# First version of a two-phase raw-Bass attention block: group norm and split-precision QKV projection, then a software-pipelined streaming softmax over eight head pairs

A Trainium2 kernel in raw Bass, reviewed for correctness before it was run.

## The reference

~~~python
import numpy as np
import jax
import jax.numpy as jnp
def _softmax(x, axis=-1):
    return jax.nn.softmax(x, axis=axis)
def _gelu(x):
    return jax.nn.gelu(x, approximate=True)
def _silu(x):
    return jax.nn.silu(x)
def _sigmoid(x):
    return jax.nn.sigmoid(x)
def _layernorm(x, axis=-1, eps=1e-5):
    m = jnp.mean(x, axis=axis, keepdims=True)
    v = jnp.var(x, axis=axis, keepdims=True)
    return (x - m) / jnp.sqrt(v + eps)
def _scatter_add(tgt, idx, src, axis=0):
    return tgt.at[idx].add(src)
def _segment_sum(src, seg, n):
    return jax.ops.segment_sum(src, seg, n)
kernel_name = 'mk_conv_preact_d1_conv_nchw512_483e7f'
def setup_inputs(seed: int = 0):
    np.random.seed(seed)
    _w = jnp.asarray
    def _rec_inputs():
        import jax
        import jax.numpy as jnp
        _gk = jax.random.key(seed)
        x = -0.0006322 + 1.001 * jax.random.normal(jax.random.fold_in(_gk, 1), (2, 512, 53, 53), jnp.float32)
        return x
    x = _rec_inputs()
    def _L0_conv_setup():
        import jax, jax.numpy as jnp
        import numpy as np
        B, C, H, W = (2, 512, 53, 53)
        N_HEADS = 8
        D_HEAD = C // N_HEADS
        key = jax.random.key(seed)
        k1, k2, k3, k4 = jax.random.split(key, 4)
        scale = D_HEAD ** (-0.5)
        return {'x': jax.random.normal(k1, (B, C, H, W), dtype=jnp.float32), 'w_in': jax.random.normal(k2, (3 * C, C), dtype=jnp.float32) * 0.02, 'pos_h': jax.random.normal(k3, (H, D_HEAD), dtype=jnp.float32) * scale, 'pos_w': jax.random.normal(k4, (W, D_HEAD), dtype=jnp.float32) * scale}
    _L0_conv_all = _L0_conv_setup()
    _L0_conv_in = {k: v for k, v in _L0_conv_all.items() if k in ('w_in', 'pos_h', 'pos_w', )}
    del _L0_conv_all
    return {
        "x": x,
        "L0_conv_w_in": _L0_conv_in["w_in"],
        "L0_conv_pos_h": _L0_conv_in["pos_h"],
        "L0_conv_pos_w": _L0_conv_in["pos_w"],
    }
def reference(x, L0_conv_w_in, L0_conv_pos_h, L0_conv_pos_w):
    import jax
    import jax.numpy as jnp
    def _L0_conv_ref(x, w_in, pos_h, pos_w):
        import jax, jax.numpy as jnp
        import numpy as np
        B, C, H, W = (2, 512, 53, 53)
        N_HEADS = 8
        D_HEAD = C // N_HEADS
        b, c, h, w = x.shape
        n, d = (N_HEADS, c // N_HEADS)
        hw = h * w
        qkv = jnp.einsum('bchw,oc->bohw', x, w_in)
        q, k, v = jnp.split(qkv, 3, axis=1)
        def to_heads(t):
            return t.reshape(b, n, d, hw).transpose(0, 1, 3, 2)
        q, k, v = (to_heads(q), to_heads(k), to_heads(v))
        scale = jnp.sqrt(jnp.asarray(d, dtype=x.dtype))
        sim = jnp.einsum('bhid,bhjd->bhij', q, k) * scale
        emb = (pos_h[:, None, :] + pos_w[None, :, :]).reshape(hw, d)
        sim = sim + jnp.einsum('bhid,jd->bhij', q, emb) * d ** (-0.5)
        attn = jax.nn.softmax(sim, axis=-1)
        out = jnp.einsum('bhij,bhjd->bhid', attn, v)
        return out.transpose(0, 1, 3, 2).reshape(b, c, h, w)
    def _gn(v, G=32, eps=1e-5):
        B_, C_, H_, W_ = v.shape
        g = v.reshape(B_, G, C_ // G, H_, W_)
        m = jnp.mean(g, axis=(2, 3, 4), keepdims=True)
        s = jnp.var(g, axis=(2, 3, 4), keepdims=True)
        return ((g - m) / jnp.sqrt(s + eps)).reshape(v.shape)
    def _ln_c(v, eps=1e-6):
        m = jnp.mean(v, axis=1, keepdims=True)
        s = jnp.var(v, axis=1, keepdims=True)
        return (v - m) / jnp.sqrt(s + eps)
    def _ln_t(v, eps=1e-5):
        m = jnp.mean(v, axis=-1, keepdims=True)
        s = jnp.var(v, axis=-1, keepdims=True)
        return (v - m) / jnp.sqrt(s + eps)
    def _to_tokens(v):
        B_, C_, H_, W_ = v.shape
        return v.reshape(B_, C_, H_ * W_).transpose(0, 2, 1)
    def _from_tokens(t, like):
        B_, C_, H_, W_ = like.shape
        return t.transpose(0, 2, 1).reshape(B_, C_, H_, W_)
    x = x + _L0_conv_ref(_gn(x), L0_conv_w_in, L0_conv_pos_h, L0_conv_pos_w)
    return x
_drawn_inputs = setup_inputs
def setup_inputs(seed=0):
    import zlib
    import numpy as np
    out = dict(_drawn_inputs(seed))
    spreads = {}
    factors = {'L0_conv_pos_h': 8.0, 'L0_conv_pos_w': 8.0}
    for name, (base, spread) in spreads.items():
        noise = np.random.default_rng([zlib.crc32(name.encode()), seed]).standard_normal(out[name].shape)
        drawn = base * np.exp(spread * noise) if base else spread * noise
        out[name] = jnp.asarray(drawn.astype(out[name].dtype))
    for name, factor in factors.items():
        out[name] = (out[name] * factor).astype(out[name].dtype)
    return out
~~~

## The kernel

A first version; none has passed the check yet.

The kernel computes group norm, QKV projection, eight-head attention with a positional term, and the residual add for a (2, 512, 53, 53) input. Every large matmul runs in float32r on hi/lo splits to keep near-fp32 accuracy. The positional embedding is folded into the keys, and the negated row maximum enters the score matmul as an extra contraction row. In the second phase each head pair is 132 steps of 940 queries by 128 keys. Scores, exp, rounding, PV, row maxima for later tiles and the output epilogue are interleaved across the five engines with hand-counted semaphores.

~~~python
import concourse.bass as bass
from concourse import mybir
from contextlib import ExitStack
import numpy as np
B, C, H, W = 2, 512, 53, 53
HEADS = 8
D = C // HEADS
T = H * W
P = 128
CB = C // P
PAIRS = B * CB
GROUP = C // 32
GN_EPS = 1e-5
KT = -(-T // P)
TP = KT * P
LAST_KEYS = T - (KT - 1) * P
UNITS = 3
QH = 470
QB = 2 * QH
TQ = UNITS * QB
MAX_CHUNKS = -(-T // QH)
CHUNKS_A_STEP = MAX_CHUNKS // 3
LEAD = 27
LAG = 3
XC = 256
NXC = TP // XC
VT = XC // P
F32 = mybir.dt.float32
F32R = mybir.dt.float32r
ALU = mybir.AluOpType
ACT = mybir.ActivationFunctionType
AX = mybir.AxisListType
def clear_semaphores(nc, sems):
    for s in sems:
        nc.sync.sem_clear(s)
    nc.all_engine_barrier()
def project(nc, x, w_t, pos_h_t, pos_w_t, group_mean, q_hi_d, q_lo_d, k_hi_d, k_lo_d, v_d):
    with ExitStack() as ctx:
        def sb(name, shape, dt=F32):
            return ctx.enter_context(nc.sbuf_tensor(name, shape, dt))
        def ps(name, shape):
            return ctx.enter_context(nc.psum_tensor(name, shape, F32))
        made = []
        def sem(name):
            made.append(ctx.enter_context(nc.semaphore(name)))
            return made[-1]
        xs = sb("x_sb", [P, B, CB, TP])
        w32 = sb("w32", [P, 1, 3 * C])
        w_hi = sb("w_hi", [P, CB, 3 * C], F32R)
        w_lo = sb("w_lo", [P, CB, 3 * C], F32R)
        pos_h = sb("pos_h", [P, H])
        pos_w = sb("pos_w", [P, W])
        emb = sb("emb", [P, 1, TP])
        avg = sb("avg", [P, P])
        NST = -(-T // 512)
        stats = sb("stats", [P, B * CB, NST, 6])
        mv = sb("mv", [P, B * CB, 2])
        g_mean = sb("g_mean", [P, B * CB])
        dev = sb("dev", [P, B * CB])
        dev2 = sb("dev2", [P, B * CB])
        var_e = sb("var_e", [P, B * CB])
        std = sb("std", [P, B * CB])
        r0 = sb("r0", [P, B * CB])
        r1 = sb("r1", [P, B * CB])
        r2 = sb("r2", [P, B * CB])
        g_rstd = sb("g_rstd", [P, B * CB])
        mean_b = sb("mean_b", [P, CB])
        rstd_b = sb("rstd_b", [P, CB])
        xn = sb("xn", [P, CB, XC])
        xn_hi = sb("xn_hi", [P, 2, CB, XC], F32R)
        xn_lo = sb("xn_lo", [P, 2, CB, XC], F32R)
        q_hi = sb("q_hi", [P, CB, XC], F32R)
        q_lo = sb("q_lo", [P, CB, XC], F32R)
        k_sum = sb("k_sum", [P, CB, XC])
        k_hi = sb("k_hi", [P, CB, XC], F32R)
        k_lo = sb("k_lo", [P, CB, XC], F32R)
        v_parts = sb("v_parts", [P, VT, HEADS, 2, D], F32R)
        q_ps = ps("q_ps", [P, CB, XC])
        k_ps = ps("k_ps", [P, CB, XC])
        v_ps = ps("v_ps", [P, VT, C])
        stat_ps = ps("stat_ps", [P, 512])
        x_loaded = sem("x_loaded")
        small_loaded = sem("small_loaded")
        w_loaded = sem("w_loaded")
        w_hi_ready = sem("w_hi_ready")
        w_lo_ready = sem("w_lo_ready")
        stat_ready = sem("stat_ready")
        stat_summed = sem("stat_summed")
        std_ready = sem("std_ready")
        chain = sem("dve_chain")
        with nc.Block() as block:
            @block.sync
            def _(sp):
                for b in range(B):
                    for c in range(CB):
                        sp.dma_start(xs[:, b, c, 0:T], x[b * CB + c, :, :]).then_inc(x_loaded, 16)
                        if b == 0 and c == 0:
                            for half in range(2):
                                rows = slice(half * D, (half + 1) * D)
                                sp.dma_start(pos_h[rows, :], pos_h_t[:, :]).then_inc(small_loaded, 16)
                                sp.dma_start(pos_w[rows, :], pos_w_t[:, :]).then_inc(small_loaded, 16)
                            sp.dma_start(avg[:, :], group_mean[:, :]).then_inc(small_loaded, 16)
            @block.scalar
            def _(act):
                for c in range(CB):
                    if c:
                        act.wait_ge(w_lo_ready, c)
                    act.dma_start(w32[:, 0, :], w_t[c * P:(c + 1) * P, :]).then_inc(w_loaded, 16)
                    act.wait_ge(w_loaded, 16 * (c + 1))
                    nc.scalar.copy(w_hi[:, c, :], w32[:, 0, :]).then_inc(w_hi_ready, 1)
                act.wait_ge(stat_ready, 3)
                nc.scalar.activation(std[:, :], var_e[:, :], ACT.Sqrt).then_inc(std_ready, 1)
            @block.gpsimd
            def _(pool):
                nc.gpsimd.memset(xs[:, :, :, T:TP], 0.0)
                nc.gpsimd.memset(emb[:, :, T:TP], 0.0)
                for c in range(CB):
                    pool.wait_ge(w_hi_ready, c + 1)
                    nc.gpsimd.tensor_tensor(w_lo[:, c, :], w32[:, 0, :], w_hi[:, c, :].bitcast(F32),
                                            ALU.subtract).then_inc(w_lo_ready, 1)
            @block.tensor
            def _(pe):
                pe.wait_ge(small_loaded, 16 * 5)
                pe.wait_ge(stat_ready, 1)
                nc.tensor.matmul(stat_ps[:, 0:B * CB], avg[:, :], mv[:, :, 0],
                                 start=True, stop=True).then_inc(stat_summed, 1)
                pe.wait_ge(stat_ready, 2)
                nc.tensor.matmul(stat_ps[:, 0:B * CB], avg[:, :], dev2[:, :],
                                 start=True, stop=True).then_inc(stat_summed, 1)
            @block.vector
            def _(dve):
                links = [0]
                def link(ins):
                    links[0] += 1
                    ins.then_inc(chain, 1)
                    dve.wait_ge(chain, links[0])
                dve.wait_ge(small_loaded, 16 * 5)
                nc.vector.tensor_scalar(pos_h[:, :], pos_h[:, :], 1.0 / D, None, ALU.mult)
                link(nc.vector.tensor_scalar(pos_w[:, :], pos_w[:, :], 1.0 / D, None, ALU.mult))
                nc.vector.tensor_tensor(emb[:, 0, 0:T].rearrange("p (i j) -> p i j", j=W),
                                        pos_h[:, :].unsqueeze(2).broadcast_to([P, H, W]),
                                        pos_w[:, :].unsqueeze(1).broadcast_to([P, H, W]), ALU.add)
                for n in range(B * CB):
                    dve.wait_ge(x_loaded, 16 * (n + 1))
                    for s in range(NST):
                        hi = min(T, (s + 1) * 512)
                        last = nc.vector.bn_stats(stats[:, n, s, :], xs[:, n // CB, n % CB, s * 512:hi])
                    link(last)
                    last = nc.vector.bn_aggr(mv[:, n, :], stats[:, n, :, :])
                last.then_inc(stat_ready, 1)
                dve.wait_ge(stat_summed, 1)
                link(nc.vector.tensor_copy(g_mean[:, :], stat_ps[:, 0:B * CB]))
                link(nc.vector.tensor_tensor(dev[:, :], mv[:, :, 0], g_mean[:, :], ALU.subtract))
                link(nc.vector.tensor_tensor(dev[:, :], dev[:, :], dev[:, :], ALU.mult))
                nc.vector.tensor_tensor(dev2[:, :], mv[:, :, 1], dev[:, :], ALU.add).then_inc(stat_ready, 1)
                dve.wait_ge(stat_summed, 2)
                nc.vector.tensor_scalar(var_e[:, :], stat_ps[:, 0:B * CB], GN_EPS, None,
                                        ALU.add).then_inc(stat_ready, 1)
                dve.wait_ge(std_ready, 1)
                link(nc.vector.reciprocal(r0[:, :], std[:, :]))
                link(nc.vector.tensor_tensor(r1[:, :], r0[:, :], r0[:, :], ALU.mult))
                link(nc.vector.tensor_tensor(r2[:, :], r1[:, :], var_e[:, :], ALU.mult))
                link(nc.vector.tensor_scalar(r1[:, :], r2[:, :], -0.5, 1.5, ALU.mult, ALU.add))
                nc.vector.tensor_tensor(g_rstd[:, :], r0[:, :], r1[:, :], ALU.mult)
        clear_semaphores(nc, made)
        ab_ready = sem("affine_ready")
        xn_ready = sem("xn_ready")
        xhi_ready = sem("xn_hi_ready")
        xlo_ready = sem("xn_lo_ready")
        q_made = sem("q_made")
        k_made = sem("k_made")
        v_made = sem("v_made")
        qhi_ready = sem("q_hi_ready")
        qlo_ready = sem("q_lo_ready")
        ksum_ready = sem("k_sum_ready")
        khi_ready = sem("k_hi_ready")
        klo_ready = sem("k_lo_ready")
        vhi_ready = sem("v_hi_ready")
        vlo_ready = sem("v_lo_ready")
        q_stored = sem("q_stored")
        k_stored = sem("k_stored")
        v_stored = sem("v_stored")
        loop_sems = made[-18:]
        with nc.Fori(0, B) as b:
            with nc.Block() as block:
                @block.sync
                def _(sp):
                    for i in range(NXC):
                        at = slice(i * XC, (i + 1) * XC)
                        sp.wait_ge(qlo_ready, i + 1)
                        sp.dma_start(q_hi_d[bass.ds(b * CB, CB), :, at].rearrange("m p t -> p m t"),
                                     q_hi[:, :, :].bitcast(F32)).then_inc(q_stored, 16)
                        sp.dma_start(q_lo_d[bass.ds(b * CB, CB), :, at].rearrange("m p t -> p m t"),
                                     q_lo[:, :, :].bitcast(F32)).then_inc(q_stored, 16)
                        sp.wait_ge(klo_ready, i + 1)
                        sp.dma_start(k_hi_d[bass.ds(b * CB, CB), :, at].rearrange("m p t -> p m t"),
                                     k_hi[:, :, :].bitcast(F32)).then_inc(k_stored, 16)
                        sp.dma_start(k_lo_d[bass.ds(b * CB, CB), :, at].rearrange("m p t -> p m t"),
                                     k_lo[:, :, :].bitcast(F32)).then_inc(k_stored, 16)
                        sp.wait_ge(vlo_ready, i + 1)
                        for t in range(VT):
                            sp.dma_start(v_d[bass.ds(b * CB, CB), i * VT + t, :, :].rearrange("m p n -> p m n"),
                                         v_parts[:, t, :, :, :].bitcast(F32).rearrange("p (m h) s d -> p m (h s d)", m=CB)
                                         ).then_inc(v_stored, 16)
                    sp.wait_ge(q_stored, 32 * NXC)
                    sp.wait_ge(k_stored, 32 * NXC)
                    sp.wait_ge(v_stored, 16 * VT * NXC)
                @block.vector
                def _(dve):
                    nc.vector.tensor_copy(mean_b[:, :], g_mean[:, bass.ds(b * CB, CB)]).then_inc(ab_ready, 1)
                    nc.vector.tensor_copy(rstd_b[:, :], g_rstd[:, bass.ds(b * CB, CB)]).then_inc(ab_ready, 1)
                    dve.wait_ge(ab_ready, 2)
                    def normalise(i):
                        if i >= 1:
                            dve.wait_ge(xlo_ready, i)
                        for c in range(CB):
                            last = nc.vector.tensor_scalar(
                                xn[:, c, :], xs[:, bass.ds(b, 1), c, i * XC:(i + 1) * XC],
                                mean_b[:, c:c + 1], rstd_b[:, c:c + 1], ALU.subtract, ALU.mult)
                        last.then_inc(xn_ready, 1)
                        dve.wait_ge(xhi_ready, i + 1)
                        nc.vector.tensor_tensor(xn_lo[:, i % 2, :, :], xn[:, :, :],
                                                xn_hi[:, i % 2, :, :].bitcast(F32),
                                                ALU.subtract).then_inc(xlo_ready, 1)
                    normalise(0)
                    for i in range(NXC):
                        if i + 1 < NXC:
                            if i >= 1:
                                dve.wait_ge(v_made, i)
                            normalise(i + 1)
                        dve.wait_ge(qhi_ready, i + 1)
                        nc.vector.tensor_tensor(q_lo[:, :, :], q_ps[:, :, :], q_hi[:, :, :].bitcast(F32),
                                                ALU.subtract).then_inc(qlo_ready, 1)
                        dve.wait_ge(k_made, i + 1)
                        if i >= 1:
                            dve.wait_ge(klo_ready, i)
                        nc.vector.tensor_tensor(
                            k_sum[:, :, :], k_ps[:, :, :],
                            emb[:, :, i * XC:(i + 1) * XC].broadcast_to([P, CB, XC]),
                            ALU.add).then_inc(ksum_ready, 1)
                        dve.wait_ge(vhi_ready, i + 1)
                        nc.vector.tensor_tensor(
                            v_parts[:, :, :, 1, :],
                            v_ps[:, :, :].rearrange("p t (h d) -> p t h d", d=D),
                            v_parts[:, :, :, 0, :].bitcast(F32), ALU.subtract).then_inc(vlo_ready, 1)
                @block.scalar
                def _(act):
                    def round_x(i):
                        act.wait_ge(xn_ready, i + 1)
                        nc.scalar.copy(xn_hi[:, i % 2, :, :], xn[:, :, :]).then_inc(xhi_ready, 1)
                    round_x(0)
                    for i in range(NXC):
                        if i + 1 < NXC:
                            round_x(i + 1)
                        act.wait_ge(q_made, i + 1)
                        if i >= 1:
                            act.wait_ge(q_stored, 32 * i)
                        nc.scalar.copy(q_hi[:, :, :], q_ps[:, :, :]).then_inc(qhi_ready, 1)
                        act.wait_ge(ksum_ready, i + 1)
                        if i >= 1:
                            act.wait_ge(k_stored, 32 * i)
                        nc.scalar.copy(k_hi[:, :, :], k_sum[:, :, :]).then_inc(khi_ready, 1)
                        act.wait_ge(v_made, i + 1)
                        if i >= 1:
                            act.wait_ge(v_stored, 16 * VT * i)
                        nc.scalar.copy(v_parts[:, :, :, 0, :],
                                       v_ps[:, :, :].rearrange("p t (h d) -> p t h d", d=D)
                                       ).then_inc(vhi_ready, 1)
                @block.gpsimd
                def _(pool):
                    for i in range(NXC):
                        pool.wait_ge(khi_ready, i + 1)
                        nc.gpsimd.tensor_tensor(k_lo[:, :, :], k_sum[:, :, :], k_hi[:, :, :].bitcast(F32),
                                                ALU.subtract).then_inc(klo_ready, 1)
                @block.tensor
                def _(pe):
                    terms = [(c, w, xp) for c in range(CB)
                             for w, xp in ((w_hi, xn_hi), (w_lo, xn_hi), (w_hi, xn_lo))]
                    def channels(out, o0, i):
                        for n, (c, w, xp) in enumerate(terms):
                            last = nc.tensor.matmul(out, w[:, c, o0:o0 + P], xp[:, i % 2, c, :],
                                                    start=(n == 0), stop=(n == len(terms) - 1))
                        return last
                    for i in range(NXC):
                        pe.wait_ge(xlo_ready, i + 1)
                        if i >= 1:
                            pe.wait_ge(qlo_ready, i)
                        for m in range(CB):
                            last = channels(q_ps[:, m, :], m * P, i)
                        last.then_inc(q_made, 1)
                        if i >= 1:
                            pe.wait_ge(ksum_ready, i)
                        for m in range(CB):
                            last = channels(k_ps[:, m, :], C + m * P, i)
                        last.then_inc(k_made, 1)
                        if i >= 1:
                            pe.wait_ge(vlo_ready, i)
                        for t in range(VT):
                            for n, (c, w, xp) in enumerate(terms):
                                last = nc.tensor.matmul(v_ps[:, t, :], xp[:, i % 2, c, t * P:(t + 1) * P],
                                                        w[:, c, 2 * C:3 * C],
                                                        start=(n == 0), stop=(n == len(terms) - 1))
                        last.then_inc(v_made, 1)
            clear_semaphores(nc, loop_sems)
HEAD_STEPS = UNITS * KT
STEPS = 2 * HEAD_STEPS
FIRST_TILE = LEAD // 3
END_TILE = FIRST_TILE + STEPS // 3
NP, NHI, NLO = 3, 4, 3
def keys_of(kt):
    return LAST_KEYS if kt == KT - 1 else P
def sums_through(g):
    unit, kt = divmod(g, KT)
    return unit * (KT - 1) + max(kt, 1)
def ring_order(steps):
    plan = []
    for g in steps:
        jobs = []
        tile, third = divmod(g + LEAD, 3)
        if tile < END_TILE:
            jobs += [("chunk", tile, CHUNKS_A_STEP * third + n) for n in range(CHUNKS_A_STEP)]
        if third == 1 and FIRST_TILE <= tile - 1 < END_TILE:
            jobs.append(("row", tile - 1, 0))
        unit, kt = divmod(g, KT)
        unit -= 1
        if 0 <= unit < 2 * UNITS:
            if kt in (3, 4):
                jobs.append(("total", unit, kt - 3))
            if kt in (6, 7):
                jobs.append(("output", unit, kt - 6))
        plan.append(jobs)
    return plan
TAIL = 8
PLAN = ring_order(range(STEPS + TAIL))
def ring_positions(plan):
    order = [job for jobs in plan for job in jobs]
    vector = [0]
    scalar = [0]
    for kind, _, _ in order:
        vector.append(vector[-1] + (kind != "row"))
        scalar.append(scalar[-1] + (kind == "row"))
    return order, vector, scalar
def attend(nc, x, out, identity, q_hi_d, q_lo_d, k_hi_d, k_lo_d, v_d):
    with ExitStack() as ctx:
        def sb(name, shape, dt=F32):
            return ctx.enter_context(nc.sbuf_tensor(name, shape, dt))
        def ps(name, shape):
            return ctx.enter_context(nc.psum_tensor(name, shape, F32))
        made = []
        def sem(name):
            made.append(ctx.enter_context(nc.semaphore(name)))
            return made[-1]
        k_parts = [sb(f"k_parts{h}", [P, TP], F32R) for h in range(2)]
        k_one = [sb(f"k_one{h}", [D + 1, TP], F32R) for h in range(2)]
        q_twice = [sb(f"q_twice{h}", [P, TQ], F32R) for h in range(2)]
        q_max = [sb(f"q_max{h}", [D + 1, TQ], F32R) for h in range(2)]
        v_parts = [sb(f"v_parts{h}", [P, KT, 2 * D], F32R) for h in range(2)]
        probs = sb("probs", [P, NP, QB])
        p_hi = sb("p_hi", [P, NHI, QB], F32R)
        p_lo = sb("p_lo", [P, NLO, QB], F32R)
        sums = sb("sums", [P, 2, QB])
        weighted = sb("weighted", [P, QB])
        inv_total = sb("inv_total", [D, QB])
        x_res = sb("x_res", [D, 2, QB])
        result = sb("result", [D, 2, QB])
        part_max = sb("part_max", [P, 2, MAX_CHUNKS])
        neg_max = sb("neg_max", [P, 2])
        ident = sb("ident", [P, P])
        fold = sb("fold", [P, D])
        ones = sb("ones", [P, D])
        scores_ps = ps("scores_ps", [P, 2, 2, 512])
        out_ps = ps("out_ps", [P, 2, 512])
        ring_ps = ps("ring_ps", [P, 2, 512])
        loads = [sem(f"head{h}_loaded") for h in range(2)]
        const_loaded = sem("const_loaded")
        const_set = sem("const_set")
        x_loaded = sem("x_res_loaded")
        stored = [sem(f"result{r}_stored") for r in range(2)]
        scores_made = sem("scores_made")
        probs_made = sem("probs_made")
        hi_made = sem("p_hi_made")
        lo_made = sem("p_lo_made")
        summed = sem("summed")
        pv_made = sem("pv_made")
        ring_filled = sem("ring_filled")
        ring_read_v = sem("ring_read_by_vector")
        ring_read_s = sem("ring_read_by_scalar")
        max_made = sem("neg_max_made")
        chunk_read = sem("chunk_read")
        copied = sem("out_ps_copied")
        added = sem("added")
        def load_head(eng, h, pair):
            rows = slice(h * D, (h + 1) * D)
            done = loads[h]
            eng.dma_start(k_parts[h][0:D, :].bitcast(F32), k_hi_d[bass.ds(pair, 1), rows, :].rearrange("o p t -> (o p) t")).then_inc(done, 16)
            eng.dma_start(k_parts[h][D:P, :].bitcast(F32), k_lo_d[bass.ds(pair, 1), rows, :].rearrange("o p t -> (o p) t")).then_inc(done, 16)
            eng.dma_start(q_twice[h][0:D, 0:TP].bitcast(F32), q_hi_d[bass.ds(pair, 1), rows, :].rearrange("o p t -> (o p) t")).then_inc(done, 16)
            eng.dma_start(q_twice[h][D:P, 0:TP].bitcast(F32), q_hi_d[bass.ds(pair, 1), rows, :].rearrange("o p t -> (o p) t")).then_inc(done, 16)
            eng.dma_start(k_one[h][0:D, :].bitcast(F32), k_hi_d[bass.ds(pair, 1), rows, :].rearrange("o p t -> (o p) t")).then_inc(done, 16)
            eng.dma_start(q_max[h][0:D, 0:TP].bitcast(F32), q_lo_d[bass.ds(pair, 1), rows, :].rearrange("o p t -> (o p) t")).then_inc(done, 16)
            eng.dma_start(v_parts[h][:, :, :].bitcast(F32),
                          v_d[bass.ds(pair, 1), :, :, h * 2 * D:(h + 1) * 2 * D].rearrange("o k p n -> p (o k) n")
                          ).then_inc(done, 16)
        HEAD_LOADED = 16 * 7
        def tile_of(tile):
            return (tile // KT) % 2, tile % KT
        def ring_bank(n):
            return ring_ps[:, n % 2, :]
        def ring_matmul(pe, job, n):
            kind, which, part = job
            bank = ring_bank(n)
            if kind == "chunk":
                h, t = tile_of(which)
                k0 = part * QH
                width = min(QH, TP - k0)
                width = min(width, T - k0 + (T - k0) % 2)
                return nc.tensor.matmul(bank[:, 0:width], q_twice[h][:, t * P:(t + 1) * P],
                                        k_parts[h][:, k0:k0 + width], start=True, stop=True)
            if kind == "row":
                return nc.tensor.matmul(bank[D:D + 1, 0:P], neg_max[:, which % 2:which % 2 + 1],
                                        ident[:, :], start=True, stop=True)
            half = slice(part * QH, (part + 1) * QH)
            if kind == "total":
                return nc.tensor.matmul(bank[0:D, 0:QH], ones[:, :], sums[:, which % 2, half],
                                        start=True, stop=True)
            return nc.tensor.matmul(bank[0:D, 0:QH], fold[:, :], weighted[:, half],
                                    start=True, stop=True)
        def read_chunk(dve, tile, part, n):
            k0 = part * QH
            width = min(QH, T - k0)
            return nc.vector.reduce_max(part_max[:, tile % 2, part:part + 1], ring_bank(n)[:, 0:width], AX.X)
        def finish_tile(dve, tile):
            return nc.vector.tensor_reduce(neg_max[:, tile % 2:tile % 2 + 1], part_max[:, tile % 2, :],
                                           AX.X, ALU.max, negate=True)
        def write_row(act, tile, n):
            h, t = tile_of(tile)
            return nc.scalar.copy(q_max[h][D:D + 1, t * P:(t + 1) * P], ring_bank(n)[D:D + 1, 0:P])
        with nc.Block() as block:
            @block.sync
            def _(sp):
                sp.dma_start(ident[:, :], identity[:, :]).then_inc(const_loaded, 16)
                for half in range(2):
                    sp.dma_start(fold[half * D:(half + 1) * D, :], identity[0:D, 0:D]).then_inc(const_loaded, 16)
                load_head(sp, 0, 0)
                sp.wait_ge(const_loaded, 48)
                sp.wait_ge(loads[0], HEAD_LOADED)
            @block.gpsimd
            def _(pool):
                nc.gpsimd.memset(ones[:, :], 1.0)
                for h in range(2):
                    nc.gpsimd.memset(k_one[h][D:D + 1, :].bitcast(F32), 1.0)
                    nc.gpsimd.memset(q_twice[h][:, TP:TQ].bitcast(F32), 0.0)
                    nc.gpsimd.memset(q_max[h][:, TP:TQ].bitcast(F32), 0.0)
            @block.tensor
            def _(pe):
                pe.wait_ge(const_loaded, 48)
                pe.wait_ge(loads[0], HEAD_LOADED)
                n = 0
                for tile in range(FIRST_TILE):
                    for part in range(MAX_CHUNKS):
                        if n >= 2:
                            pe.wait_ge(chunk_read, n - 1 - tile)
                        if part < 2 and tile >= 1:
                            pe.wait_ge(ring_read_s, tile)
                        ring_matmul(pe, ("chunk", tile, part), n).then_inc(ring_filled, 1)
                        n += 1
                    pe.wait_ge(max_made, tile + 1)
                    pe.wait_ge(chunk_read, MAX_CHUNKS * (tile + 1))
                    ring_matmul(pe, ("row", tile, 0), n).then_inc(ring_filled, 1)
                    n += 1
            @block.vector
            def _(dve):
                n = 0
                for tile in range(FIRST_TILE):
                    if tile >= 2:
                        dve.wait_ge(ring_read_s, tile - 1)
                    for part in range(MAX_CHUNKS):
                        dve.wait_ge(ring_filled, n + 1)
                        read_chunk(dve, tile, part, n).then_inc(chunk_read, 1)
                        n += 1
                    n += 1
                    dve.wait_ge(chunk_read, MAX_CHUNKS * (tile + 1))
                    finish_tile(dve, tile).then_inc(max_made, 1)
            @block.scalar
            def _(act):
                for tile in range(FIRST_TILE):
                    n = (MAX_CHUNKS + 1) * tile + MAX_CHUNKS
                    act.wait_ge(ring_filled, n + 1)
                    write_row(act, tile, n).then_inc(ring_read_s, 1)
        clear_semaphores(nc, made)
        order, before_v, before_s = ring_positions(PLAN)
        def units_at(g, offset):
            unit, kt = divmod(g, KT)
            return unit - 1 if kt == offset and 1 <= unit <= 2 * UNITS else None
        with nc.Fori(0, PAIRS) as pair:
            with nc.Block() as block:
                def store(sp, u, pair):
                    h, j = divmod(u, UNITS)
                    q0, width = j * QB, min(QB, T - j * QB)
                    sp.wait_ge(added, u + 1)
                    sp.dma_start(out[bass.ds(pair, 1), h * D:(h + 1) * D, q0:q0 + width].rearrange("o p t -> (o p) t"),
                                 result[:, u % 2, 0:width]).then_inc(stored[u % 2], 16)
                @block.sync
                def _(sp):
                    load_head(sp, 1, pair)
                    for u in range(2 * UNITS):
                        h, j = divmod(u, UNITS)
                        q0, width = j * QB, min(QB, T - j * QB)
                        if u >= 2:
                            sp.wait_ge(added, u - 1)
                        sp.dma_start(x_res[:, u % 2, 0:width],
                                     x[bass.ds(pair, 1), h * D:(h + 1) * D, q0:q0 + width].rearrange("o p t -> (o p) t")
                                     ).then_inc(x_loaded, 16)
                        if u == UNITS + 1:
                            sp.wait_ge(pv_made, HEAD_STEPS)
                            load_head(sp, 0, (pair + 1) & (PAIRS - 1))
                        if u >= 1:
                            store(sp, u - 1, pair)
                    store(sp, 2 * UNITS - 1, pair)
                    for r in range(2):
                        sp.wait_ge(stored[r], 16 * UNITS)
                    for h in range(2):
                        sp.wait_ge(loads[h], HEAD_LOADED)
                @block.tensor
                def _(pe):
                    n = 0
                    for g in range(STEPS + TAIL):
                        if g < STEPS:
                            unit, kt = divmod(g, KT)
                            h, j = divmod(unit, UNITS)
                            rows = keys_of(kt)
                            keys = slice(kt * P, kt * P + rows)
                            if g >= 2:
                                pe.wait_ge(probs_made, g - 1)
                            if kt == 0:
                                tiles = h * KT + min(KT, -(-(j + 1) * QB // P)) - FIRST_TILE
                                if tiles > 0:
                                    pe.wait_ge(ring_read_s, tiles)
                            for half in range(2):
                                q0 = j * QB + half * QH
                                nc.tensor.matmul(scores_ps[0:rows, g % 2, half, 0:QH], k_parts[h][:, keys],
                                                 q_twice[h][:, q0:q0 + QH], start=True, stop=False)
                            for half in range(2):
                                q0 = j * QB + half * QH
                                last = nc.tensor.matmul(scores_ps[0:rows, g % 2, half, 0:QH], k_one[h][:, keys],
                                                        q_max[h][:, q0:q0 + QH], start=False, stop=True)
                            last.then_inc(scores_made, 1)
                        for job in PLAN[g]:
                            kind, which, part = job
                            if n >= 2:
                                if order[n - 2][0] == "row":
                                    pe.wait_ge(ring_read_s, before_s[n - 1])
                                else:
                                    pe.wait_ge(ring_read_v, before_v[n - 1])
                            if kind == "chunk" and part == 0 and tile_of(which)[1] == 0:
                                pe.wait_ge(loads[tile_of(which)[0]], HEAD_LOADED)
                            if kind == "row":
                                pe.wait_ge(max_made, which - FIRST_TILE + 1)
                            if kind == "total" and part == 0:
                                pe.wait_ge(summed, (which + 1) * (KT - 1))
                            if kind == "output" and part == 0:
                                pe.wait_ge(copied, which + 1)
                            ring_matmul(pe, job, n).then_inc(ring_filled, 1)
                            n += 1
                        s = g - LAG
                        if 0 <= s < STEPS:
                            unit, kt = divmod(s, KT)
                            rows = keys_of(kt)
                            pe.wait_ge(lo_made, s + 1)
                            if kt == 0 and unit >= 1:
                                pe.wait_ge(copied, unit)
                            v_tile = v_parts[unit // UNITS][0:rows, kt, :]
                            for half in range(2):
                                cols = slice(half * QH, (half + 1) * QH)
                                nc.tensor.matmul(out_ps[:, half, 0:QH], v_tile, p_hi[0:rows, s % NHI, cols],
                                                 start=(kt == 0), stop=False)
                                last = nc.tensor.matmul(out_ps[:, half, 0:QH], v_tile, p_lo[0:rows, s % NLO, cols],
                                                        start=False, stop=(kt == KT - 1))
                            last.then_inc(pv_made, 1)
                @block.scalar
                def _(act):
                    n = 0
                    rows_due = []
                    for g in range(STEPS + TAIL):
                        if g < STEPS:
                            rows = keys_of(g % KT)
                            act.wait_ge(scores_made, g + 1)
                            if g >= NP:
                                act.wait_ge(lo_made, g - NP + 1)
                                act.wait_ge(summed, sums_through(g - NP))
                            nc.scalar.activation(
                                probs[0:rows, g % NP, :].rearrange("p (a n) -> p a n", a=2),
                                scores_ps[0:rows, g % 2, :, 0:QH], ACT.Exp, scale=float(D) ** 0.5
                            ).then_inc(probs_made, 1)
                        s = g - 1
                        if 0 <= s < STEPS:
                            rows = keys_of(s % KT)
                            act.wait_ge(probs_made, s + 1)
                            if s >= NHI:
                                act.wait_ge(pv_made, s - NHI + 1)
                            nc.scalar.copy(p_hi[0:rows, s % NHI, :], probs[0:rows, s % NP, :]).then_inc(hi_made, 1)
                        unit = units_at(g, LAG + 1)
                        if unit is not None:
                            act.wait_ge(pv_made, (unit + 1) * KT)
                            if unit >= 1:
                                act.wait_ge(ring_filled, order.index(("output", unit - 1, 1)) + 1)
                            nc.scalar.copy(weighted[:, :].rearrange("p (a n) -> p a n", a=2),
                                           out_ps[:, :, 0:QH]).then_inc(copied, 1)
                        for kind, which, part in PLAN[g]:
                            if kind == "row":
                                act.wait_ge(ring_filled, n + 1)
                                write_row(act, which, n).then_inc(ring_read_s, 1)
                            n += 1
                @block.gpsimd
                def _(pool):
                    for g in range(STEPS):
                        rows = keys_of(g % KT)
                        pool.wait_ge(hi_made, g + 1)
                        if g >= NLO:
                            pool.wait_ge(pv_made, g - NLO + 1)
                        nc.gpsimd.tensor_tensor(p_lo[0:rows, g % NLO, :], probs[0:rows, g % NP, :],
                                                p_hi[0:rows, g % NHI, :].bitcast(F32),
                                                ALU.subtract).then_inc(lo_made, 1)
                @block.vector
                def _(dve):
                    n = 0
                    chunks = 0
                    adds = 0
                    for g in range(STEPS + TAIL):
                        for kind, which, part in PLAN[g]:
                            if kind == "row":
                                n += 1
                                continue
                            dve.wait_ge(ring_filled, n + 1)
                            half = slice(part * QH, (part + 1) * QH)
                            if kind == "chunk":
                                done = which - FIRST_TILE
                                if part == 0 and done >= 2:
                                    dve.wait_ge(ring_read_s, done - 1)
                                read_chunk(dve, which, part, n).then_inc(ring_read_v, 1)
                                if part == MAX_CHUNKS - 1:
                                    dve.wait_ge(ring_read_v, before_v[n + 1])
                                    finish_tile(dve, which).then_inc(max_made, 1)
                            elif kind == "total":
                                if which >= 1:
                                    dve.wait_ge(added, which)
                                nc.vector.reciprocal(inv_total[:, half], ring_bank(n)[0:D, 0:QH]).then_inc(ring_read_v, 1)
                            else:
                                r = which % 2
                                if which >= 2 and part == 0:
                                    dve.wait_ge(stored[r], 16 * (which // 2))
                                    dve.wait_ge(added, which - 1)
                                dve.wait_ge(ring_read_v, before_v[n])
                                nc.vector.tensor_tensor(result[:, r, half], ring_bank(n)[0:D, 0:QH],
                                                        inv_total[:, half], ALU.mult).then_inc(ring_read_v, 1)
                                if part == 1:
                                    j = which % UNITS
                                    width = min(QB, T - j * QB)
                                    dve.wait_ge(ring_read_v, before_v[n + 1])
                                    dve.wait_ge(x_loaded, 16 * (which + 1))
                                    nc.vector.tensor_tensor(result[:, r, 0:width], result[:, r, 0:width],
                                                            x_res[:, r, 0:width], ALU.add).then_inc(added, 1)
                            n += 1
                        s = g - 1
                        if 0 <= s < STEPS and s % KT > 0:
                            unit, kt = divmod(s, KT)
                            rows = keys_of(kt)
                            dve.wait_ge(probs_made, s + 1)
                            if kt == 1:
                                if unit >= 2:
                                    dve.wait_ge(ring_filled, order.index(("total", unit - 2, 1)) + 1)
                                first = probs[:, (s - 1) % NP, :]
                            else:
                                dve.wait_ge(summed, adds)
                                first = sums[:, unit % 2, :]
                            nc.vector.tensor_tensor(sums[0:rows, unit % 2, :], first[0:rows, :],
                                                    probs[0:rows, s % NP, :], ALU.add).then_inc(summed, 1)
                            adds += 1
            clear_semaphores(nc, made)
def attention_block(nc, x, w_t, pos_h_t, pos_w_t, group_mean, identity, out):
    q_hi_d = nc.dram_tensor("q_hi_d", [PAIRS, P, TP], F32, kind="Internal").ap()
    q_lo_d = nc.dram_tensor("q_lo_d", [PAIRS, P, TP], F32, kind="Internal").ap()
    k_hi_d = nc.dram_tensor("k_hi_d", [PAIRS, P, TP], F32, kind="Internal").ap()
    k_lo_d = nc.dram_tensor("k_lo_d", [PAIRS, P, TP], F32, kind="Internal").ap()
    v_d = nc.dram_tensor("v_d", [PAIRS, KT, P, 4 * D], F32, kind="Internal").ap()
    project(nc, x, w_t, pos_h_t, pos_w_t, group_mean, q_hi_d, q_lo_d, k_hi_d, k_lo_d, v_d)
    attend(nc, x, out, identity, q_hi_d, q_lo_d, k_hi_d, k_lo_d, v_d)
def kernel(**inputs):
    import concourse.bacc as bacc
    from concourse.bass_utils import run_bass_kernel_spmd
    x = np.ascontiguousarray(inputs["x"]).reshape(PAIRS, P, T)
    arrays = {
        "in_x": x,
        "in_w_t": np.ascontiguousarray(np.asarray(inputs["L0_conv_w_in"]).T),
        "in_pos_h_t": np.ascontiguousarray(np.asarray(inputs["L0_conv_pos_h"]).T),
        "in_pos_w_t": np.ascontiguousarray(np.asarray(inputs["L0_conv_pos_w"]).T),
        "in_group_mean": np.kron(np.eye(P // GROUP, dtype=np.float32),
                                 np.full((GROUP, GROUP), 1.0 / GROUP, np.float32)),
        "in_identity": np.eye(P, dtype=np.float32),
    }
    nc = bacc.Bacc("TRN2", target_bir_lowering=False, num_devices=1)
    args = [nc.dram_tensor(n, a.shape, F32, kind="ExternalInput").ap() for n, a in arrays.items()]
    out = nc.dram_tensor("out", [PAIRS, P, T], F32, kind="ExternalOutput").ap()
    attention_block(nc, *args, out)
    r = run_bass_kernel_spmd(nc, [arrays], core_ids=[0])
    return r.results[0]["out"].reshape(B, C, H, W)
~~~

## The check

The check is the build for the chip, then a run in the instruction-level simulator with its race detector on. The run must end, and the outputs must be finite and agree with the reference within bounds. The ways it can end:

A. it passes
B. a data race: two accesses to the same memory (SBUF, PSUM or DRAM) that nothing orders, a PSUM bank conflict among them
C. a semaphore race: a wait that different increments can meet, or an increment or clear that is not ordered with a wait and can change what the wait sees
D. deadlock or hang: instructions wait on each other for ever, whether the build finds the cycle, the simulator stops, or the run times out
E. NaN or inf turns up in an output or on the way
F. wrong values: finite, but they differ from the reference by more than the check allows
G. a read of memory that was never written or still holds another tile's data, or an access out of bounds
H. the build refuses the kernel: no space, an operand or instruction that the hardware rules do not allow, or a check of the builder such as low-precision accumulation
I. the chip stops the program with an error

## The review, before the run

**Space.** `project` uses about 208,300 bytes per partition, just under the roughly 208 KiB (212,992 bytes) that the Trainium skill's SBUF page gives as usable. It uses 7 PSUM banks. `attend` uses about 181 KB and exactly 8 banks, and each accumulation half has its own bank. Both fit.

**Project, setup.** `w32` is serialised by `w_loaded`, `w_hi_ready` and `w_lo_ready`. `stat_ready` goes 1, 2, 3 and is waited at 1, 2, 3. The Newton chain is linked op by op. `made[-18:]` takes one semaphore too many (`chain`), which is harmless.

**Project, loop.** `xn_hi[i % 2]` is rewritten only after `v_made` covers its last reader. `q_ps`, `k_ps` and `v_ps` are each freed by the subtract or add that reads them last. Store counts are exact: 32 per trip for q, k and v, with nothing further in flight at a wait. The 7 pad columns of `xs` and `emb` are memset.

**x_loaded.** In `project`, eight DMAs share it while DVE waits at 16·(n+1). In `attend`, two `x_res` loads can be in flight at `dve.wait_ge(x_loaded, 16 * (which + 1))`. The skill's DMA page warns that a later DMA's increments can fill an earlier count. This is a real weakness if the detector does not treat one queue as ordered.

**Ring.** `before_v` and `before_s` count correctly for the n-2 bank. Rows for tiles 14, 21, 29, 36 and 43 are planned at g = 19, 40, 64, 85 and 106, before units start at 22, 44, 66, 88 and 110. `neg_max` and `part_max` reuse is guarded by `ring_read_s`. In the preamble, the loose count at part 0 is covered by the earlier wait for all chunks.

**Probs, p_hi, p_lo, sums.** `sums_through` gives unit·21 + max(kt, 1), which is right for kt = 0. The depths 3, 4 and 3 match their waits. The last key tile uses 121 rows throughout.

**Head reload.** Head 0 is reloaded after `pv_made` reaches 66. Tile 44 waits for `loads[0]`. SP's order of loads and stores makes progress.

**out_ps hand-over, the least trustworthy place.** PE processes PV three steps late. PV for s = 22, the first of unit 1, is at PE step g = 25, where `if kt == 0 and unit >= 1: pe.wait_ge(copied, unit)` requires `copied >= 1`.

That increment comes from ACT's copy of `out_ps` to `weighted`, placed by `units_at(g, LAG + 1)`. With `LAG + 1 = 4`, unit 0 is copied at g = 26.

At g = 26, ACT first executes `act.wait_ge(scores_made, g + 1)`, which needs 27. PE has issued scores for steps 0 to 25, so `scores_made` stops at 26. Scores 26 come in PE's next step, behind the blocked PV wait.

- PE, step 25: waits for `copied >= 1`.
- ACT, step 26: waits for `scores_made >= 27` before it can reach the copy.

No other instruction increments either semaphore, and each engine's stream passes its waits in order. `pv_made` reaches 22 at PE step 24, so the data for the copy is ready. Only the placement closes the cycle. Copying at g = 25, or before the exp at g = 26, would break it. The cycle lies in the first trip of the `PAIRS` loop and does not depend on timing.

The other engines drain and stop. Pool finishes p_lo(24) and waits for `hi_made >= 26`. DVE runs out of ring fills. SP waits for `added >= 1`.

**Numerics.** 8·q·(k + emb/64) matches the reference scaling. Rounding of the maximum cancels in the softmax. No wrong value is expected before the stall.

**What could come earlier.** The build could refuse an operand, for example the [P,1,256] input against a [P,256] output in `tensor_scalar`, or unrounded float32r data arriving by DMA. The detector could also object to `x_loaded`. Neither is as certain as the cycle.

A 0.02, B 0.03, C 0.10, D 0.71, E 0.01, F 0.02, G 0.02, H 0.08, I 0.01

Forecast: D.

## The result

The version failed with a semaphore race.

~~~text
SemaphoreRace: DVE (I-120) waits for semaphore $100 x_loaded >= 32, which can be met by SP (I-58) (incremented it to 32) and also by SP (I-64) (incremented it to 128): on hardware the wait may pass after either.
~~~

## The repair

A later version passed the same check. Against the failing version:

~~~diff
--- before.py
+++ after.py
@@ -79,7 +79,7 @@
         k_ps = ps("k_ps", [P, CB, XC])
         v_ps = ps("v_ps", [P, VT, C])
         stat_ps = ps("stat_ps", [P, 512])
-        x_loaded = sem("x_loaded")
+        x_loaded = [sem(f"x{n}_loaded") for n in range(B * CB)]
         small_loaded = sem("small_loaded")
         w_loaded = sem("w_loaded")
         w_hi_ready = sem("w_hi_ready")
@@ -93,7 +93,7 @@
             def _(sp):
                 for b in range(B):
                     for c in range(CB):
-                        sp.dma_start(xs[:, b, c, 0:T], x[b * CB + c, :, :]).then_inc(x_loaded, 16)
+                        sp.dma_start(xs[:, b, c, 0:T], x[b * CB + c, :, :]).then_inc(x_loaded[b * CB + c], 16)
                         if b == 0 and c == 0:
                             for half in range(2):
                                 rows = slice(half * D, (half + 1) * D)
@@ -141,7 +141,7 @@
                                         pos_h[:, :].unsqueeze(2).broadcast_to([P, H, W]),
                                         pos_w[:, :].unsqueeze(1).broadcast_to([P, H, W]), ALU.add)
                 for n in range(B * CB):
-                    dve.wait_ge(x_loaded, 16 * (n + 1))
+                    dve.wait_ge(x_loaded[n], 16)
                     for s in range(NST):
                         hi = min(T, (s + 1) * 512)
                         last = nc.vector.bn_stats(stats[:, n, s, :], xs[:, n // CB, n % CB, s * 512:hi])
@@ -374,7 +374,7 @@
         loads = [sem(f"head{h}_loaded") for h in range(2)]
         const_loaded = sem("const_loaded")
         const_set = sem("const_set")
-        x_loaded = sem("x_res_loaded")
+        x_loaded = [sem(f"x_res{r}_loaded") for r in range(2)]
         stored = [sem(f"result{r}_stored") for r in range(2)]
         scores_made = sem("scores_made")
         probs_made = sem("probs_made")
@@ -446,11 +446,15 @@
                 sp.wait_ge(loads[0], HEAD_LOADED)
             @block.gpsimd
             def _(pool):
-                nc.gpsimd.memset(ones[:, :], 1.0)
+                fills = [(ones[:, :], 1.0)]
                 for h in range(2):
-                    nc.gpsimd.memset(k_one[h][D:D + 1, :].bitcast(F32), 1.0)
-                    nc.gpsimd.memset(q_twice[h][:, TP:TQ].bitcast(F32), 0.0)
-                    nc.gpsimd.memset(q_max[h][:, TP:TQ].bitcast(F32), 0.0)
+                    fills += [(k_one[h][D:D + 1, :].bitcast(F32), 1.0),
+                              (q_twice[h][:, TP:TQ].bitcast(F32), 0.0),
+                              (q_max[h][:, TP:TQ].bitcast(F32), 0.0)]
+                for n, (where, value) in enumerate(fills):
+                    if n >= 1:
+                        pool.wait_ge(const_set, n)
+                    nc.gpsimd.memset(where, value).then_inc(const_set, 1)
             @block.tensor
             def _(pe):
                 pe.wait_ge(const_loaded, 48)
@@ -510,7 +514,7 @@
                             sp.wait_ge(added, u - 1)
                         sp.dma_start(x_res[:, u % 2, 0:width],
                                      x[bass.ds(pair, 1), h * D:(h + 1) * D, q0:q0 + width].rearrange("o p t -> (o p) t")
-                                     ).then_inc(x_loaded, 16)
+                                     ).then_inc(x_loaded[u % 2], 16)
                         if u == UNITS + 1:
                             sp.wait_ge(pv_made, HEAD_STEPS)
                             load_head(sp, 0, (pair + 1) & (PAIRS - 1))
@@ -599,7 +603,7 @@
                             if s >= NHI:
                                 act.wait_ge(pv_made, s - NHI + 1)
                             nc.scalar.copy(p_hi[0:rows, s % NHI, :], probs[0:rows, s % NP, :]).then_inc(hi_made, 1)
-                        unit = units_at(g, LAG + 1)
+                        unit = units_at(g, LAG)
                         if unit is not None:
                             act.wait_ge(pv_made, (unit + 1) * KT)
                             if unit >= 1:
@@ -657,7 +661,7 @@
                                     j = which % UNITS
                                     width = min(QB, T - j * QB)
                                     dve.wait_ge(ring_read_v, before_v[n + 1])
-                                    dve.wait_ge(x_loaded, 16 * (which + 1))
+                                    dve.wait_ge(x_loaded[r], 16 * (which // 2 + 1))
                                     nc.vector.tensor_tensor(result[:, r, 0:width], result[:, r, 0:width],
                                                             x_res[:, r, 0:width], ALU.add).then_inc(added, 1)
                             n += 1
~~~

## Which parts matter

Each of these was run through the same check:

- only the part of the repair at lines 449 to 453 (from `nc.gpsimd.memset(ones[:, :], 1.0)`) of the failing version: failed with a semaphore race, as before
- the repair without its part at lines 449 to 453 (from `nc.gpsimd.memset(ones[:, :], 1.0)`) of the failing version: failed with a data race ("RaceCondition: Serialization hazard (Pool instruction with Q7 core 4 writing SBUF partitions 64-79 then Pool instruction with Q7 core 0 writing SBUF partitions 64-79): the earlier instruction is Pool instruction #34 and engine Pool is only synchronized with Pool instructions through #33 when the current instruction issues; two Q7 cores both reading, or both writing, the same 16 SBUF partitions at the same time can corrupt data and hang the Pool engine (seen on trn2 hardware). Make the Pool engine wait for the earlier instruction's completion before it is")

## Why

The fault is one semaphore shared by eight DMAs that are in flight together. In `project`, SP issues `sp.dma_start(xs[:, b, c, 0:T], x[b * CB + c, :, :]).then_inc(x_loaded, 16)` for all eight blocks, with no wait between them. DVE then consumes block by block with `dve.wait_ge(x_loaded, 16 * (n + 1))`.

The message fits that loop. The semaphore is named `x_loaded`; the one in `attend` is built as `sem("x_res_loaded")`. The wait for 32 is the one for n = 1. Block 0 is loaded first, five small loads follow, and then come blocks 1 to 7. Seven consecutive instructions from I-58 to I-64 match those blocks: I-58 brings the count to 2 · 16 = 32 and I-64 to 8 · 16 = 128.

The wait for 32 is meant to say that block 1 has landed. A count has no memory of which DMA raised it. If block 0 has posted 16, block 1 twelve and later blocks four, the value is already 32 and part of block 1 is missing. The Trainium skill's page "DMA: Bandwidth & Descriptors" says that completion is not first-in-first-out per issuing engine, and describes this filling of a count. The last wait, for 128, is free of doubt, because it needs every increment.

The repair makes `x_loaded` a list of eight semaphores. Each DMA increments its own, and DVE waits with `dve.wait_ge(x_loaded[n], 16)`. Sixteen on that semaphore can come only from block n, so this is a cure, not a way to quiet the checker.

The split of `x_res_loaded` into two removes the same pattern in `attend`. There the load for unit u is issued once `added` reaches u - 1, so the load for u - 1 can still be in flight while DVE waits for it. With one semaphore per slot, a slot's next load is issued only after the add that read the previous one. That this place would have been flagged on its own is not run.

The other DMA counts differ. `small_loaded` is waited only at its total of 80. Each `w_loaded` load is waited for before the next is issued.

The Pool memset lines have nothing to do with the message: with only that part applied the check failed with a semaphore race as before. They are needed for a second fault, since the repair without them failed with a data race between Pool memsets. The new `const_set` waits order each memset after the one before it.

The change from `units_at(g, LAG + 1)` to `units_at(g, LAG)` also leaves this message alone. By the code it removes a deadlock. In PE's step 25, `pe.wait_ge(copied, unit)` needs `copied` at 1, and the scores of step 26 stand after that wait. In ACT's step 26, `act.wait_ge(scores_made, g + 1)` needs 27, and the first copy of `out_ps` stands after that wait. PE has signalled only 26, so each waits for the other. With `LAG` the copy falls in step 25, where ACT needs only 26. No run isolates this line. The cycle lies in `attend`, after the barrier in the `clear_semaphores` call that follows `project`'s first block, so in execution `x_loaded` comes first.

The evidence does not show why the tool names the wait for 32 and not the one for 16, or which two memsets the Pool message means.

## On a chip

Yes by the skill's DMA page: it reports stale reads on trn2 when in-flight DMAs share a semaphore, and asks for one per in-flight slot. Here `bn_stats` could read rows of `xs` that have not landed and give a wrong group mean and variance. The run itself shows only the checker's objection, not a stale read.

## The review in hindsight

The review named the cause and chose another letter. It wrote that "eight DMAs share it while DVE waits at 16·(n+1)" and cited the page that warns of it, yet gave C 0.10.

The step that went wrong is "This is a real weakness if the detector does not treat one queue as ordered", followed by "Neither is as certain as the cycle." The condition was left open although the same page says that completion is not first-in-first-out per issuing engine. SP has no wait between the eight DMAs, so nothing else orders their increments.

Order was also left out. The check printed one failure here. The `x_loaded` waits stand in `project`'s first block, which is followed by `clear_semaphores` with a barrier; the deadlock stands in the pair loop of `attend`. Even a certain deadlock there comes second in execution, unless the build finds the cycle.

The deadlock reasoning agrees with the code, and the repair moves exactly that copy, though no run shows the hang. The unordered memsets on Pool in `attend`, which a run showed to be a data race, were not examined.

## What to carry to other kernels

Where several DMAs increment one semaphore, check whether a wait for a partial count can happen while a later DMA is in flight. If so, and the later DMA was issued with no wait for the counted ones, the count does not say which DMA landed, even from one queue; give each in-flight slot its own semaphore, wait only for the total, or wait for each DMA before the next is issued. When a kernel holds several suspected faults, place them in program order before choosing which one shows first; a fault that the build finds comes before any in the run. Back-to-back Pool instructions that write the same partitions from different cores need a wait between them too.
